# A change to a kernel

A Trainium2 kernel in raw Bass. Each change is traced through the code before it is run; then its result is given, and at the end why.

## The inputs

From the reference program:

~~~python
kernel_name = 'mk_xattn_seq_d4_seqx_r4_81c7d5'
~~~

The reference program's inputs, by name, type and shape:

~~~text
x: float32 [16, 256, 256]
ctx_1024: float32 [16, 77, 256]
itok_BxS2_4_31999: int32 [16, 77]
ctxb_2048x64: float32 [16, 77, 64]
L0_xattn_ln1_g: float32 [256]
L0_xattn_ln1_b: float32 [256]
L0_xattn_ln2_g: float32 [256]
L0_xattn_ln2_b: float32 [256]
L0_xattn_ln3_g: float32 [256]
L0_xattn_ln3_b: float32 [256]
L0_xattn_a1_wq: float32 [256, 256]
L0_xattn_a1_wk: float32 [256, 256]
L0_xattn_a1_wv: float32 [256, 256]
L0_xattn_a1_wo: float32 [256, 256]
L0_xattn_a1_bo: float32 [256]
L0_xattn_a2_wq: float32 [256, 256]
L0_xattn_a2_wk: float32 [256, 256]
L0_xattn_a2_wv: float32 [256, 256]
L0_xattn_a2_wo: float32 [256, 256]
L0_xattn_a2_bo: float32 [256]
L0_xattn_ff_w1: float32 [256, 2048]
L0_xattn_ff_b1: float32 [2048]
L0_xattn_ff_w2: float32 [1024, 256]
L0_xattn_ff_b2: float32 [256]
L0_xattn_d_q1: float32 [1]
L0_xattn_d_k1: float32 [1]
L0_xattn_d_v1: float32 [1]
L0_xattn_d_w1: float32 [1]
L0_xattn_d_q2: float32 [1]
L0_xattn_d_k2: float32 [1]
L0_xattn_d_v2: float32 [1]
L0_xattn_d_w2: float32 [1]
L1_xattn_sa_norm_w: float32 [256]
L1_xattn_sa_wq: float32 [256, 256]
L1_xattn_sa_wk: float32 [256, 256]
L1_xattn_sa_wv: float32 [256, 256]
L1_xattn_sa_wo: float32 [256, 256]
L1_xattn_ca_norm_w: float32 [256]
L1_xattn_ca_wq: float32 [256, 256]
L1_xattn_ca_wk: float32 [256, 256]
L1_xattn_ca_wv: float32 [256, 256]
L1_xattn_ca_wo: float32 [256, 256]
L1_xattn_mlp_norm_w: float32 [256]
L1_xattn_w_gate: float32 [256, 1024]
L1_xattn_w_up: float32 [256, 1024]
L1_xattn_w_down: float32 [1024, 256]
L2_xattn_A: float32 [64, 64]
L2_xattn_Bmat: float32 [256, 64]
L2_xattn_Cmat: float32 [64, 256]
L2_xattn_W_in: float32 [256, 256]
L2_xattn_b_in: float32 [256]
L2_xattn_W_qkv: float32 [768, 256]
L2_xattn_b_qkv: float32 [768]
L2_xattn_W_o: float32 [256, 256]
L2_xattn_b_o: float32 [256]
L2_xattn_W_prog: float32 [256, 64]
L2_xattn_b_prog: float32 [256]
L2_xattn_g1: float32 [256]
L2_xattn_beta1: float32 [256]
L2_xattn_g2: float32 [256]
L2_xattn_beta2: float32 [256]
L3_xattn_Wq: float32 [256, 256]
L3_xattn_Wkv: float32 [256, 512]
L3_xattn_Wfc: float32 [256, 256]
L3_xattn_bfc: float32 [256]
L3_xattn_gamma: float32 [256]
L3_xattn_beta: float32 [256]
~~~

## The kernel

This version passes the check below. Parts that the changes do not touch are left out, as marked.

~~~python
from contextlib import ExitStack
import concourse.bass as bass
import concourse.mybir as mybir
from concourse.alu_op_type import AluOpType as ALU
ACT = mybir.ActivationFunctionType
F32 = mybir.dt.float32
BF16 = mybir.dt.bfloat16
X = mybir.AxisListType.X
P = 128
BATCH, TOKENS, D = 16, 256, 256
CTX = 77
KT = D // P
TT = TOKENS // P
STREAMS = 3
TWO = 2
HID = 1024
# ... lines 17 to 27 stand in the diff
FFB = 2 * len(COLS)
NCOLS = FFB + 2 * MT
# ... lines 30 to 35 left out
        self.wq, self.wk, self.wv, self.wo, self.ln, self.next = wq, wk, wv, wo, ln, nxt
        self.dh = D // heads
        self.nk = TOKENS if self_attn else CTX
        self.nkt = TT if self_attn else 1
        self.units = [(0, 0), (0, 1), (1, 0), (1, 1)] if self_attn else [(0, 0), (1, 0)]
        self.kp = P if self_attn else CTX
        self.score_parts = [(half, tile, i) for half in range(1 if heads == 8 else KT) for tile in range(self.nkt) for i in range(2)]
        self.halves = 1 if heads == 8 else KT
ATTENTIONS = [
# ... lines 45 to 50 left out
A1, A2, SA, CA, MH = ATTENTIONS
# ... lines 52 to 54 left out
RESIDUAL_BIAS = {"ln1": "a1_bo", "ln2": "a2_bo", "ln3": "ff_b2", "lnq": "b_o", "lnu": "b_prog"}
BEFORE = {"ln2": "a1", "ln3": "a2", "sa_n": "geglu", "ca_n": "sa", "mlp_n": "ca", "lnq": "swiglu", "lnu": "mh"}
class Plan:
    def __init__(self):
        self.us, self.after, self.fills = {}, {}, {}
    def add(self, engine, kind, what, part, p, us, *after, fills=()):
        task = (engine, kind, what, part, p)
        self.us[task], self.after[task], self.fills[task] = us, [t for t in after if t], fills
        return task
    def order(self):
        followers = {t: [] for t in self.us}
        missing = {}
        for t, before in self.after.items():
# ... lines 68 to 72 left out
        while todo:
            t = todo.pop()
            rest[t] = self.us[t] + max([HOP + rest[f] for f in followers[t]], default=0.0)
            for b in set(self.after[t]):
# ... lines 77 to 83 stand in the diff
        ready = [t for t in self.us if not missing[t]]
        soonest = {t: 0.0 for t in ready}
# ... lines 86 to 127 left out
        self.end = end
# ... lines 129 to 131 left out
def plan():
    work = Plan()
    context = {}
    def earlier(p, *task):
        return (*task, p - STREAMS) if p >= STREAMS else None
    def norm(name, p, *before):
# ... lines 138 to 142 left out
        bias = work.add("pool", "bias", name, 0, p, 1.25, x, used) if name in RESIDUAL_BIAS else None
        used = earlier(p, "tensor", "drive", None, 0) if name == "ln1" else None
        x = work.add("tensor", "norm", name, 0, p, 0.55, x, used,
                     fills=[((name, p), 1, ("scalar", "norm", name, 0, p))])
# ... lines 147 to 150 left out
    def project(a, p, hT, reader, what, us, *before):
        full = work.add("tensor", what, a, 0, p, 1.85, hT,
                        fills=[((what[0], a.name, p), 1, (reader, what, a, 0, p))])
        return work.add(reader, what, a, 0, p, us, full, *before)
    def quantised(a, p, hT, bias):
        q = project(a, p, hT, "vector", "queries", 1.05, earlier(p, "scalar", "store", None, 0) if a is A1 else None)
        q = work.add("pool", "spread", a, "q", p, 1.05, q)
        if a.self_attn:
            k = project(a, p, hT, "vector", "keys", 1.05)
            v = work.add("pool", "zeros", a, 0, p, 1.0, earlier(p, "tensor", "weigh", CA, (KT - 1, 0)))
            v = project(a, p, hT, "vector", "values", 1.6, q, v)
            k = work.add("pool", "spread", a, "k", p, 2.1, k)
        else:
            k = work.add("pool", "spread", a, "k", p, 0.8, context[a, "keys"],
                         earlier(p, "tensor", "scores", A2, (len(A2.units) - 1, 1)))
            v = work.add("vector", "values", a, 0, p, 0.35, context[a, "values"], ("tensor", "weigh", A1, 1, p))
        turned, evacuated, weighed, o = {}, [], None, []
        for u, (ft, qt) in enumerate(a.units):
            for i in range(2):
                reader = ("scalar", "exps", a, (u, i), p) if a.self_attn else ("vector", "maxima", a, (u, i), p)
                s = work.add("tensor", "scores", a, (u, i), p, 0.5, q, k, turned.get(2 * u + i - RING),
                             fills=[(("s", a.name, u, i, p), 2, reader)])
                e = work.add("vector", "maxima", a, (u, i), p, 1.75 if a.self_attn else 1.7, s)
                e = work.add("scalar", "exps", a, (u, i), p, 3.1 if a.self_attn else 0.75, e)
# ... lines 175 to 185 stand in the diff
                evacuated = []
                o.append(work.add("scalar", "outputs", a, ft, p, 0.5, weighed))
        return out(a, p, bias, *o)
    def soft(a, p, hT, bias):
        q = project(a, p, hT, "scalar", "queries", 1.15 if a.heads == 16 else 0.75)
# ... lines 191 to 197 left out
        weighed, o = {}, []
        for half in range(a.halves):
            m = []
            for part in a.score_parts:
                if part[0] == half:
                    s = work.add("tensor", "scores", a, part, p, 0.85 if a.self_attn else 0.75, q, k,
                                 fills=[(("s", a.name, part, p), 2, ("vector", "maxima", a, part, p))])
                    m.append(work.add("vector", "maxima", a, part, p, 1.25 if a.self_attn else 1.0, s))
            t = work.add("tensor", "turn_max", a, half, p, 0.5 if a.halves == 2 else 1.0, *m,
                         fills=[(("t", a.name, half, p), 1, ("vector", "shift", a, half, p))])
            t = work.add("vector", "shift", a, half, p, 1.0, t)
            for kt in range(a.nkt):
                e = []
                for i in range(2):
                    s = work.add("tensor", "scores_t", a, (half, kt, i), p, 0.85 if a.halves == 2 else 2.1, t,
                                 fills=[(("st", a.name, half, kt, i, p), 2, ("scalar", "exps", a, (half, kt, i), p))])
# ... lines 214 to 216 left out
                for ft in [half] if a.halves == 2 else range(KT):
                    weighed[ft, kt] = work.add("tensor", "weigh", a, (ft, kt), p, 1.3, *e, v,
                                               weighed.get((ft, kt - 1)),
                                               fills=[] if kt else [(("o", a.name, ft, p), 1, ("vector", "outputs", a, ft, p))])
# ... lines 221 to 223 left out
    def mlp(name, p, hT, bias):
        acts = []
        for m in range(MT):
            f = work.add("tensor", "hidden", name, m, p, 1.85, hT, fills=[(("f", name, m, p), 1, ("vector", "hidden", name, m, p))])
            g = work.add("scalar", "hidden", name, m, p, 0.5, f, acts[m - 4] if m >= 4 else None)
            acts.append(work.add("vector", "hidden", name, m, p, 0.4, g, *acts[-1:]))
        y = work.add("tensor", "down", name, 0, p, 7.4, acts[-1], fills=[(("y", name, p), 1, ("vector", "residual", name, 0, p))])
        return work.add("vector", "residual", name, 0, p, 0.7, y, bias)
    def context_of(a, p, *before):
        before = list(before)
# ... lines 234 to 239 stand in the diff
        else:
            keys_used, values_used = ("pool", "spread", A2, "k", p), ("scalar", "values", CA, 0, p)
        for what, reader, used in (("keys", "vector" if a.quant else "scalar", keys_used),
                                   ("values", "scalar" if a is CA else "vector", values_used)):
            full = work.add("tensor", "context_" + what, a, 0, p, 0.95, used, *before,
                            fills=[((what[0], a.name, p), 1, (reader, "context_" + what, a, 0, p))])
            before.append(full)
            context[a, what] = work.add(reader, "context_" + what, a, 0, p, 0.6, full)
    for p in range(BATCH):
        context_of(A2, p)
# ... lines 250 to 256 stand in the diff
        x = mlp("geglu", p, *norm("ln3", p, x))
# ... lines 258 to 264 stand in the diff
        context_of(MH, p, work.add("scalar", "norm", "lnc", 0, p, 0.6, c))
        x = mlp("swiglu", p, *norm("mlp_n", p, x))
        x = soft(MH, p, *norm("lnq", p, x))
        h, bias = norm("lnu", p, x)
        u = work.add("tensor", "drive", None, 0, p, 1.0, h, fills=[(("u", p), 1, ("scalar", "drive", None, 0, p))])
# ... lines 270 to 272 left out
def plan3():
    work = Plan()
    units = [(ft, g) for ft in range(KT) for g in range(4)]
    def earlier(b, *task):
        return (*task, b - TWO) if b >= TWO else None
    for b in range(BATCH):
        def add(engine, kind, part, us, *after, fills=()):
            return work.add(engine, kind, None, part, b, us, *after,
                            fills=[(key, 1, (e, k, None, n, b)) for key, e, k, n in fills])
# ... lines 282 to 296 left out
        for u, (ft, g) in enumerate(units):
# ... lines 298 to 317 left out
ORDER, ORDER3 = PLAN.order(), PLAN3.order()
FF1, FF2 = 4096, 8192
class Signal:
    def __init__(self, nc, ctx, name, counts, by=1):
# ... lines 322 to 324 left out
    def next(self, key):
        self.n += 1
        self.counts[key] = self.n
        return self.sem, self.by
    def at(self, key):
        return self.sem, self.by * self.counts.get(key, 1)
# ... lines 331 to 335 left out
        self.work, self.psum, self.signals, self.n = work, psum, signals, 0
    def tile(self, key):
        return self.psum[:, self.work.banks[key][0], :]
# ... lines 339 to 341 left out
    def filled(self, key):
        self.n += 1
        self.jobs[key] = self.n
        return self.full, 1
    def at(self, key):
        return self.full, self.jobs.get(key, 1)
    def released(self, key, signal, result):
        self.releases[key] = (signal.name, result)
        return signal.next(result)
# ... lines 351 to 354 left out
def build(nc, t, counts):
    with ExitStack() as ctx:
        def sb(name, shape, dt=F32):
            return ctx.enter_context(nc.sbuf_tensor(name, shape, dt))
        signals = {}
        def sig(name, by=1):
            signals[name] = Signal(nc, ctx, name, counts, by)
            return signals[name]
# ... lines 363 to 368 left out
        identb = sb("identb", [P, P], BF16)
# ... lines 370 to 381 left out
        x_res = [sb(f"x_res{p}", [P, TT, D]) for p in range(STREAMS)] * BATCH
# ... lines 383 to 390 left out
        vc = sb("vc", [CTX, STREAMS, D])
        ctxT = sb("ctxT", [P, STREAMS, KT, CTX])
        ctok = [sb(f"ctok{p}", [CTX, D]) for p in range(STREAMS)] * BATCH
        st = [sb(f"st{p}", [P, TT, 6]) for p in range(2 * STREAMS)]
        mv = [sb(f"mv{p}", [P, TT, 2]) for p in range(2 * STREAMS)]
# ... lines 396 to 402 stand in the diff
        G = free0[:, 4096:8192].rearrange("p (b t) -> p b t", b=BATCH)
        w3 = free0[:, 8192:10240]
        rows3 = rows[:, 0:3, :]
        def area(p, first, size):
            return work_[p][:, first:first + size]
        def tiles(flat, n):
            return flat.rearrange("p (f t) -> p f t", f=n)
# ... lines 410 to 422 left out
        def qx(p):
            return area(p, 1024, 1024).rearrange("p (j f t) -> p j f t", j=2, f=KT)
        def rc(p):
            return tiles(area(p, 2048, 512), KT)
        def tn(p):
            return tiles(area(p, 2560, 512), KT)
# ... lines 429 to 440 stand in the diff
            return tiles(area(p, 3072, 2048), MT)
# ... lines 442 to 448 stand in the diff
            c = 2 * COLS.index(name) + ft
            return cols[:, c:c + 1]
        def row(name):
            return rows[:, ROWS.index(name), :]
        setup_in = ctx.enter_context(nc.semaphore("setup_in"))
        w1_in = ctx.enter_context(nc.semaphore("w1_in"))
        w2_in = ctx.enter_context(nc.semaphore("w2_in"))
        w0_in = [ctx.enter_context(nc.semaphore(f"w0_in{n}")) for n in range(3)]
        consts = ctx.enter_context(nc.semaphore("consts"))
        cmask = ctx.enter_context(nc.semaphore("cmask"))
        setup_v = ctx.enter_context(nc.semaphore("setup_v"))
        setup_t = ctx.enter_context(nc.semaphore("setup_t"))
        setup_a = ctx.enter_context(nc.semaphore("setup_a"))
        passed = ctx.enter_context(nc.semaphore("passed"))
        banks = Banks(nc, ctx, "", counts, psum, signals, PLAN)
        x_loaded = [sig(f"x_loaded{p}", 16) for p in range(STREAMS)]
# ... lines 465 to 470 stand in the diff
        xhat_ready = sig("xhat_ready")
        hT_ready = sig("hT_ready")
# ... lines 473 to 477 left out
        max_ready = sig("max_ready")
        exp_done = sig("exp_done")
# ... lines 480 to 486 stand in the diff
        gate_ready = sig("gate_ready")
        act_ready = sig("act_ready")
# ... lines 489 to 491 left out
        weighed = sig("weighed")
# ... lines 493 to 495 left out
        q_ready_v, kT_ready_v, v_ready_v = sig("q_ready_v"), sig("kT_ready_v"), sig("v_ready_v")
# ... lines 497 to 508 left out
        with nc.Block() as block:
            @block.sync
            def _(eng):
# ... lines 512 to 514 left out
                eng.dma_start(area(0, 1024, 640), t["w_drive"]).then_inc(setup_in, 16)
                eng.wait_ge(cmask, 2)
                eng.dma_start(a_pad[0:STATE, 0:STATE], t["AT"]).then_inc(setup_in, 16)
                eng.dma_start(cw[:, :], t["cw"]).then_inc(setup_in, 16)
                eng.dma_start(w[0][:, 0:2048], t["w_l0"][:, 0:2048]).then_inc(w0_in[0], 16)
# ... lines 520 to 536 stand in the diff
                eng.memset(ident[:, :], 0.0).then_inc(cmask, 1)
                eng.memset(identb[:, :], 0.0).then_inc(cmask, 1)
                eng.memset(mask16[:, :], 1.0).then_inc(cmask, 1)
                eng.memset(onesp[:, :], 1.0).then_inc(cmask, 1)
                eng.memset(half[:, :], -0.5).then_inc(consts, 1)
                eng.wait_ge(cmask, 5)
                for m in (ident, identb):
                    eng.affine_select(out=m[:, :], in_=m[:, :], compare_op=ALU.not_equal, fill=1.0, base=0,
                                      pattern=[[-1, P]], channel_multiplier=1).then_inc(consts, 1)
# ... lines 546 to 548 left out
                eng.affine_select(out=mask16[:, :], in_=mask16[:, :], compare_op=ALU.is_ge, fill=0.0, base=15,
                                  pattern=[[16, 8]], channel_multiplier=-1).then_inc(cmask, 1)
# ... lines 551 to 563 stand in the diff
                    if p < STREAMS:
                        return
# ... lines 566 to 568 left out
                def rstds(name, n, p):
                    q, n, tt = (STREAMS + p % STREAMS, CTX, 1) if name == "lnc" else (p % STREAMS, P, TT)
                    eng.wait_ge(*moments.at(("ms", name, p)))
                    eng.tensor_tensor(rstd[q][0:n, 0:tt], ms[q][0:n, 0:tt], half[0:n, 0:tt], ALU.pow) \
                        .then_inc(*rstd_ready.next((name, p)))
                def bias(name, n, p):
                    eng.wait_ge(*xhat_ready.at((name, p)))
                    r = bcast(row(RESIDUAL_BIAS[name]).unsqueeze(1), [P, TT, D])
                    eng.tensor_tensor(x_res[p][:, :, :], x_res[p][:, :, :], r, ALU.add).then_inc(*bias_added.next((name, p)))
                def spread(a, what, p):
                    if what == "q":
# ... lines 580 to 583 left out
                        eng.tensor_scalar(qB(p), temp("q", p), -MAGIC, 1.0, ALU.add, ALU.mult).then_inc(*qB_ready.next((a.name, p)))
# ... lines 585 to 588 left out
                    else:
                        src = kc[:, p % STREAMS, :, :].rearrange("p a b -> p (a b)")
                        if p >= STREAMS:
                            eng.wait_ge(*banks.at(("s", A2.name, len(A2.units) - 1, 1, p - STREAMS)))
# ... lines 593 to 596 left out
                def probs(a, part, p):
                    u, i = part
                    e = e_part(a, u, i, p).rearrange("p (c n) -> p c n", n=CTX)
                    eng.wait_ge(*norm_step.at(("p", a.name, u, i, p)))
                    eng.tensor_tensor(e, e, bcast(rsum[:, stat(p, u, i), :].unsqueeze(2), [P, 8, CTX]), ALU.mult) \
# ... lines 602 to 610 stand in the diff
            @block.tensor
            def _(eng):
                eng.wait_ge(setup_in, 96)
                wd = area(0, 1024, 640)
# ... lines 615 to 617 left out
                                   wd[:, 512 + k * STATE:512 + (k + 1) * STATE], start=(k == 0), stop=(k == KT - 1))
                for k in range(KT):
# ... lines 620 to 626 stand in the diff
                def ready(key, *needs):
                    take_bank(eng, banks, key, *needs)
                def norm(name, n, p):
                    if name == "lnc":
# ... lines 631 to 635 left out
                        mm.then_inc(*banks.filled(key))
# ... lines 637 to 722 left out
                def turn_max(a, half, p):
# ... lines 724 to 729 left out
                    mm.then_inc(*banks.filled(key))
                def scores_t(a, part, p):
                    half, kt, i = part
# ... lines 733 to 735 left out
                    for j in range(2):
                        for r in range(2):
# ... lines 738 to 741 left out
                                mm = eng.matmul(out, sel[g, :], tn(p)[g, j, :], start=False, stop=True)
                            else:
# ... lines 744 to 769 stand in the diff
                    key = ("o", a.name, ft, p)
                    needs = [(exp_done, (a.name, ft if a.heads == 16 else 0, kt, i, p)) for i in range(2)]
                    if not ft and not kt:
                        needs.append((v_ready_v if a is MH else v_ready, (a.name, p)))
                    if kt:
                        for i in range(2):
                            eng.wait_ge(*exp_done.at((a.name, ft, kt, i, p)))
                    else:
                        ready(key, *needs)
                    for j in range(2):
                        for c in range(4):
                            n = 2 * (ft * a.nkt + kt if a.heads == 16 else 0) + c // 2
                            slot = 2 * (c % 2) + (ft if a is MH else j)
# ... lines 783 to 796 left out
                def hidden(name, m, p):
# ... lines 798 to 808 left out
                    mm.then_inc(*banks.filled(key))
                def down(name, n, p):
# ... lines 811 to 819 left out
                    mm.then_inc(*banks.filled(key))
                def drive(a, n, p):
                    key = ("u", p)
                    ready(key, (hT_ready, ("lnu", p)))
                    for k in range(KT):
                        mm = eng.matmul(banks.tile(key)[0:STATE, 0:TOKENS], wb[:, k, :], hT[p][:, k, :],
# ... lines 826 to 832 stand in the diff
                    steps[kind](a, n, p)
            @block.vector
            def _(eng):
# ... lines 836 to 840 left out
                eng.tensor_tensor(qs[:, :, 4:5], sv[:, :, 0:1], sv[:, :, 1:2], ALU.mult).then_inc(setup_v, 1)
                eng.tensor_tensor(qs[:, :, 5:6], sv[:, :, 2:3], sv[:, :, 3:4], ALU.mult).then_inc(setup_v, 1)
                eng.wait_ge(setup_v, 4)
                eng.tensor_scalar(qs[:, :, 4:5], qs[:, :, 4:5], float(A1.dh) ** -0.5, None, ALU.mult).then_inc(setup_v, 1)
                eng.wait_ge(cmask, 7)
                eng.wait_ge(consts, 3)
# ... lines 847 to 858 left out
                def moments_of(name, _, p):
                    q, n, tt, src, dst = norm_tiles(name, p)
# ... lines 861 to 1009 left out
                        eng.transpose(turned, banks.tile(key)[:, TOKENS:2 * TOKENS]).then_inc(*rc_ready.next(("turned", a.name, ft, p)))
# ... lines 1011 to 1020 left out
                    eng.transpose(wide, banks.tile(key)).then_inc(*banks.released(key, rc_ready, ("turned", a.name, ft, p)))
# ... lines 1022 to 1033 left out
                def probs(a, part, p):
# ... lines 1035 to 1038 left out
                    if a is A2:
                        eng.tensor_reduce(sums[:, r, mine], e_part(a, u, i, p).rearrange("p (c n) -> p c n", n=CTX), X, ALU.add) \
                            .then_inc(*norm_step.next(("sum", *key)))
                        eng.wait_ge(*norm_step.at(("sum", *key)))
                    eng.reciprocal(rden[:, r, mine], sums[:, r, mine]).then_inc(*norm_step.next(("den", *key)))
                    eng.wait_ge(*norm_step.at(("den", *key)))
                    eng.tensor_scalar(rsum[:, r, mine], rden[:, r, mine], qs[:, ATTENTIONS.index(a), 3:4], None, ALU.mult) \
                        .then_inc(*norm_step.next(("p", *key)))
                    if a is A2:
                        return
                    eng.wait_ge(*norm_step.at(("p", *key)))
                    for h in range(4):
                        e = e_part(a, u, i, p)[:, h * TOKENS:(h + 1) * TOKENS]
                        ins = eng.tensor_scalar(e, e, rsum[:, r, h:h + 1], 255.0, ALU.mult, ALU.min)
                    ins.then_inc(*norm_step.next(("up", *key)))
                def round_off(a, part, p):
# ... lines 1055 to 1061 stand in the diff
                    key = ("y", name, p)
                    eng.wait_ge(*banks.at(key))
# ... lines 1064 to 1066 left out
                    eng.tensor_tensor(x, x, banks.tile(key), ALU.add).then_inc(*banks.released(key, res_ready, (name, p)))
                def hidden(name, m, p):
# ... lines 1069 to 1076 left out
                    ins.then_inc(*banks.released(key, act_ready, (name, m, p)))
                steps = {"moments": moments_of, "normalise": normalise, "context_keys": context_keys,
# ... lines 1079 to 1084 left out
            def _(eng):
# ... lines 1086 to 1136 left out
                def keys(a, n, p):
                    key = ("k", a.name, p)
                    eng.wait_ge(*banks.at(key))
                    for j in range(2):
                        eng.activation(kx(a, p)[:, j, :, :].rearrange("p f t -> p (f t)"), banks.tile(key), ACT.Identity,
                                       bias=par[:, 4 + j:5 + j], scale=par[:, j:j + 1]) \
                            .then_inc(*banks.released(key, kT_ready, (a.name, p) if j else (a.name, p, 0)))
                def queries(a, n, p):
                    key = ("q", a.name, p)
                    eng.wait_ge(*banks.at(key))
                    for j in range(2):
                        if a is MH:
                            ins = eng.activation(qT(p)[:, j, :], banks.tile(key)[:, j * TOKENS:(j + 1) * TOKENS], ACT.Identity,
                                                 bias=bqs[:, j:j + 1], scale=float(a.dh) ** -0.5)
# ... lines 1151 to 1154 left out
                def values(a, n, p):
# ... lines 1156 to 1165 left out
                def exps(a, u, p):
# ... lines 1167 to 1171 left out
                    e = e_part(a, u, i, p)
                    if a is A2:
                        eng.activation(e, e, ACT.Exp, scale=qs[:, ATTENTIONS.index(a), 4:5]).then_inc(*exp_done.next((a.name, u, i, p)))
                        return
                    key = ("s", a.name, u, i, p)
                    s = banks.pair(key).rearrange("p r (j n) -> p (r j) n", j=2)
                    for h in range(4):
                        ins = eng.activation(e[:, h * TOKENS:(h + 1) * TOKENS], s[:, h, :], ACT.Exp,
                                             bias=nbias[:, r, h:h + 1], scale=qs[:, ATTENTIONS.index(a), 4:5],
                                             accum_out=sums[:, r, h:h + 1])
                    ins.then_inc(*banks.released(key, exp_done, (a.name, u, i, p)))
                def soft_exps(a, part, p):
                    half, kt, i = part
# ... lines 1185 to 1187 left out
                    if n >= RING:
                        f, t_ = divmod((n - RING) // 2, a.nkt)
                        if t_ == a.nkt - 1:
                            eng.wait_ge(*banks.at(("o", a.name, f, p)))
                        else:
# ... lines 1193 to 1214 stand in the diff
                    eng.activation(oT[p][:, ft, :], banks.tile(key)[:, 0:TOKENS], ACT.Identity,
                                   scale=qs[:, ATTENTIONS.index(a), 5:6]) \
                        .then_inc(*banks.released(key, oT_ready, (a.name, ft, p)))
                def hidden(name, m, p):
# ... lines 1219 to 1222 left out
                    if name == "geglu":
                        c = FFB + MT + m
                        ins = eng.activation(gate(m, p), banks.tile(key)[:, TOKENS:2 * TOKENS], ACT.Gelu,
                                             bias=cols[:, c:c + 1])
# ... lines 1227 to 1229 left out
                def drive(a, n, p):
                    key = ("u", p)
                    eng.wait_ge(*banks.at(key))
                    eng.activation(uT(p), banks.tile(key)[0:STATE, 0:TOKENS], ACT.Identity, bias=bb[:, 0:1]) \
                        .then_inc(*banks.released(key, uT_ready, p))
                def store(a, n, p):
                    eng.wait_ge(*uT_ready.at(p))
                    eng.dma_start(drive_all[p], uT(p)).then_inc(*u_stored[p % STREAMS].next(p))
                    eng.wait_ge(*bias_added.at(("lnu", p)))
                    eng.dma_start(res_all[p], x_res[p][:, :, :]).then_inc(*r_stored[p % STREAMS].next(p))
# ... lines 1240 to 1246 stand in the diff
                for p in range(BATCH - STREAMS, BATCH):
                    eng.wait_ge(*r_stored[p % STREAMS].at(p))
                    eng.wait_ge(*u_stored[p % STREAMS].at(p))
        drive_in = ctx.enter_context(nc.semaphore("drive_in"))
        probs_in = ctx.enter_context(nc.semaphore("probs_in"))
        late_in = ctx.enter_context(nc.semaphore("late_in"))
        zeroed = ctx.enter_context(nc.semaphore("zeroed"))
        blank = ctx.enter_context(nc.semaphore("blank"))
        mean_step = ctx.enter_context(nc.semaphore("mean_step"))
        probs_spread = ctx.enter_context(nc.semaphore("probs_spread"))
        au_done = ctx.enter_context(nc.semaphore("au_done"))
        ag_done = ctx.enter_context(nc.semaphore("ag_done"))
        g_ready = ctx.enter_context(nc.semaphore("g_ready"))
# ... lines 1260 to 1315 left out
        stored = [sig(f"stored{p}", 16) for p in range(TWO)]
# ... lines 1317 to 1402 left out
                def ready(key, *needs):
                    take_bank(eng, banks3, key, *needs)
# ... lines 1405 to 1427 left out
                def turn(_, n, b):
                    key = ("decT", b)
                    ready(key, (dec_ready, b))
                    for ft in range(KT):
                        for tt in range(TT):
                            c = (ft * TT + tt) * P
                            mm = eng.transpose(banks3.tile(key)[:, c:c + P], dec[b][:, tt, ft * P:(ft + 1) * P], ident[:, :])
                    mm.then_inc(*banks3.filled(key))
# ... lines 1436 to 1546 left out
                def turn(_, n, b):
                    key = ("decT", b)
                    eng.wait_ge(*banks3.at(key))
                    if b >= TWO:
                        eng.wait_ge(*banks3.at(("q", b - TWO)))
                    eng.activation(hT[b % TWO][:, :, :].rearrange("p a b -> p (a b)"), banks3.tile(key), ACT.Copy) \
                        .then_inc(*banks3.released(key, decT_ready, b))
# ... lines 1554 to 1625 left out
def kernel(**inputs):
# ... lines 1627 to 1630 left out
    def program(counts):
        nc = bacc.Bacc("TRN2", target_bir_lowering=False, num_devices=1, dynamic_dma_scratch_size=1024)
        t = {n[3:]: nc.dram_tensor(n, a.shape, F32, kind="ExternalInput").ap() for n, a in arrays.items()}
        t["res"] = nc.dram_tensor("res", (BATCH // 2, 2, P, TT, D), F32).ap()
# ... lines 1635 to 1644 left out
~~~

## The check

Each version is built for the chip and then run in the instruction-level simulator with its race detector on. The run must end, and the outputs must be finite and agree with the reference within bounds. A version can fail by a data race, a semaphore race, a deadlock, NaN or inf, wrong values, a read of memory that it has not written, or a refusal by the build. The simulator fills memory that was never written with NaN and refuses most reads of bytes that still belong to an earlier tile.

## Change 1, to the kernel above

~~~diff
--- before.py
+++ after.py
@@ -17,11 +17,9 @@
 MT = HID // P
 STATE = 64
 MAGIC = 1.5 * 2.0 ** 23
-OFFSET = 16384
-MAGIC16 = MAGIC + OFFSET
-U16 = mybir.dt.uint16
 RING = 3
 LAG = 3.0
+TURN, LAND = 2.5, 2.5
 HOP = 0.15
 COLS = ["ln1_g", "ln1_b", "ln2_g", "ln2_b", "ln3_g", "ln3_b", "sa_w", "ca_w", "mlp_w",
         "g1", "beta1", "g2", "beta2", "b_q", "b_k", "b_in"]
@@ -77,7 +75,7 @@
                 left[b] -= 1
                 if not left[b]:
                     todo.append(b)
-        end, free = {}, {"tensor": 0.0, "vector": 0.0, "scalar": 0.0, "pool": 0.0, "clock": 0.0}
+        end, free = {}, {"tensor": 0.0, "vector": 0.0, "scalar": 0.0, "pool": 0.0, "sync": 0.0, "clock": 0.0}
         order, holder = {e: [] for e in free}, [None] * 8
         self.banks, self.prior = {}, {}
         at = {t: n for n, t in enumerate(sorted(self.us, key=lambda t: -rest[t]))}
@@ -175,11 +173,10 @@
                 e = work.add("vector", "probs", a, (u, i), p, 2.1 if a.self_attn else 1.4, e)
                 if not a.self_attn:
                     e = work.add("pool", "probs", a, (u, i), p, 1.25, e)
-                e = work.add("pool" if a.self_attn else "vector", "round", a, (u, i), p, 2.05 if a.self_attn else 0.45, e)
-                turned[2 * u + i] = work.add("tensor", "turn", a, (u, i), p, 0.85, e,
-                                        fills=[(("t", a.name, u, i, p), 1, ("scalar", "evacuate", a, (u, i), p))])
-                evacuated.append(work.add("scalar", "evacuate", a, (u, i), p, 1.1, turned[2 * u + i],
-                                          weighed if a.self_attn else None, v if a.self_attn else None))
+                e = work.add("pool" if a.self_attn else "vector", "round", a, (u, i), p, 2.05 if a.self_attn else 1.0, e)
+                turned[2 * u + i] = work.add("sync", "turn", a, (u, i), p, TURN, e,
+                                             weighed if a.self_attn else None, v if a.self_attn else None)
+                evacuated.append(turned[2 * u + i])
             if qt or not a.self_attn:
                 weighed = work.add("tensor", "weigh", a, ft, p, 0.9 if a.self_attn else 0.5, *evacuated, v,
                                    fills=[(("o", a.name, ft, p), 1, ("scalar", "outputs", a, ft, p))])
@@ -234,6 +231,7 @@
         if a is A2:
             keys_used, values_used = earlier(p, "tensor", "scores_t", MH, (0, 0, 1)), earlier(p, "tensor", "weigh", MH, (1, 0))
             before = [earlier(p, "tensor", "context_" + what, MH, 0) for what in ("keys", "values")]
+            before = [work.add("clock", "loaded", "ctx", 0, p, LAND, work.add("sync", "load", "ctx", 0, p, 0.3, *before))]
             before.append(("scalar", "store", None, 0, p - STREAMS - 1) if p > STREAMS else None)
         elif a is CA:
             keys_used, values_used = earlier(p, "tensor", "scores_t", CA, (1, 0, 1)), ("vector", "values", A2, 0, p)
@@ -250,7 +248,9 @@
         late = [work.add("clock", "lag", None, 0, p, LAG * p) if 0 < p < STREAMS else None]
         late += [("tensor", "context_" + what, MH, 0, p - STREAMS - 1) for what in ("keys", "values") if p > STREAMS]
         late.append(("scalar", "store", None, 0, p - STREAMS - 1) if p > STREAMS else None)
-        x = work.add("clock", "load", None, 0, p, 5.5, earlier(p, "scalar", "store", None, 0))
+        x = work.add("clock", "stored", None, 0, p, LAND, earlier(p, "scalar", "store", None, 0)) if p >= STREAMS else None
+        x = work.add("sync", "load", "x", 0, p, 0.3, x)
+        x = work.add("clock", "loaded", "x", 0, p, LAND, x)
         x = quantised(A1, p, *norm("ln1", p, *late, x))
         x = quantised(A2, p, *norm("ln2", p, x))
         context_of(CA, p)
@@ -258,7 +258,9 @@
         x = soft(SA, p, *norm("sa_n", p, x))
         x = soft(CA, p, *norm("ca_n", p, x))
         used = [("tensor", "context_" + what, CA, 0, p) for what in ("keys", "values")]
-        c = work.add("vector", "moments", "lnc", 0, p, 0.5, earlier(p, "tensor", "norm", "lnc", 0), *late)
+        c = work.add("sync", "load", "tok", 0, p, 0.3, earlier(p, "tensor", "norm", "lnc", 0))
+        c = work.add("clock", "loaded", "tok", 0, p, LAND, c)
+        c = work.add("vector", "moments", "lnc", 0, p, 0.5, c, *late)
         c = work.add("pool", "rstd", "lnc", 0, p, 0.7, c)
         c = work.add("vector", "normalise", "lnc", 0, p, 0.4, c)
         c = work.add("tensor", "norm", "lnc", 0, p, 0.3, c, *used, fills=[(("lnc", p), 1, ("scalar", "norm", "lnc", 0, p))])
@@ -396,7 +398,6 @@
         ms = [sb(f"ms{p}", [P, TT]) for p in range(2 * STREAMS)]
         rstd = [sb(f"rstd{p}", [P, TT]) for p in range(2 * STREAMS)]
         nmax, nbias, sums, rsum, rden = (sb(n, [P, STREAMS * RING, 8]) for n in ("nmax", "nbias", "sums", "rsum", "rden"))
-        offset = sb("offset", [P, 1])
         inv = sb("inv", [P, STREAMS, KT, 16])
         free0 = w[0]
         S = free0[:, 0:4096].rearrange("p (b t) -> p b t", b=BATCH)
@@ -429,12 +430,19 @@
         def e_part(a, u, i, p):
             n = (2 * u + i) % RING
             return area(p, 1024 + 1024 * n, 1024 if a is A1 else 8 * CTX)
+        def rounded_part(a, u, i, p):
+            n = (2 * u + i) % RING
+            return area(p, 1024 + 1024 * n, 512).bitcast(BF16)
+        def part_slot(u, i, p):
+            return p % STREAMS * RING + (2 * u + i) % RING
         def vpadb(p):
             return vpad[p][:, :, :, :].rearrange("p k h d -> p (k h d)").bitcast(BF16).rearrange("p (k h d) -> p k h d", k=TT, h=16)
         def temp(what, p):
             return area(p, 4096 + 512 * "qkv".index(what), 512)
         def ptb(p):
             return tiles(area(p, 4096, 2048).bitcast(BF16), 16)
+        def ptb2(p):
+            return tiles(area(p, 4096, 2048).bitcast(BF16), 32)
         def pt(n, p):
             return area(p, 3072 + 1024 * (n % RING), 1024)
         def actT(p):
@@ -442,7 +450,7 @@
         def gate(m, p):
             return area(p, 1024 + 256 * (m % 4), TOKENS)
         def stat(p, u, i):
-            return p % STREAMS * RING + (2 * u + i) % RING
+            return part_slot(u, i, p)
         def weight(a, off, n=D):
             return w[a.src][:, off:off + KT * n].rearrange("p (k n) -> p k n", k=KT)
         def col(name, ft):
@@ -465,6 +473,7 @@
         tok_loaded = [sig(f"tok_loaded{p}", 16) for p in range(STREAMS)]
         c_loaded = [sig(f"c_loaded{p}", 16) for p in range(STREAMS)]
         r_stored = [sig(f"r_stored{p}", 16) for p in range(STREAMS)]
+        turned = [sig(f"turned{n}", 16) for n in range(STREAMS * RING)]
         u_stored = [sig(f"u_stored{p}", 16) for p in range(STREAMS)]
         moments = sig("moments")
         rstd_ready = sig("rstd_ready")
@@ -480,7 +489,6 @@
         norm_step = sig("norm_step")
         probs_ready_v, probs_ready_p = sig("probs_ready_v"), sig("probs_ready_p")
         pt_ready_v = sig("pt_ready_v")
-        pt_ready_a = sig("pt_ready_a")
         oT_ready = sig("oT_ready")
         bias_added = sig("bias_added")
         res_ready = sig("res_ready")
@@ -520,17 +528,38 @@
                 x_all = t["x"].rearrange("s b p t d -> (s b) p t d")
                 ctxT_all = t["ctxT"]
                 ctx_all = t["ctx"]
-                for b in range(BATCH):
-                    if b >= STREAMS:
-                        eng.wait_ge(*banks.at(("lnc", b - STREAMS)))
-                    eng.dma_start(ctok[b][:, :], ctx_all[b]).then_inc(*tok_loaded[b % STREAMS].next(b))
-                    if b >= STREAMS:
-                        eng.wait_ge(*banks.at(("v", "mh", b - STREAMS)))
-                    eng.dma_start(ctxT[:, b % STREAMS, :, :].rearrange("p b c -> p (b c)"), ctxT_all[b]) \
-                        .then_inc(*c_loaded[b % STREAMS].next(b))
-                    if b >= STREAMS:
-                        eng.wait_ge(*r_stored[b % STREAMS].at(b - STREAMS))
-                    eng.dma_start(x_res[b][:, :, :], x_all[b]).then_inc(*x_loaded[b % STREAMS].next(b))
+                def load(what, n, b):
+                    if what == "tok":
+                        if b >= STREAMS:
+                            eng.wait_ge(*banks.at(("lnc", b - STREAMS)))
+                        eng.dma_start(ctok[b][:, :], ctx_all[b]).then_inc(*tok_loaded[b % STREAMS].next(b))
+                    elif what == "ctx":
+                        if b >= STREAMS:
+                            eng.wait_ge(*banks.at(("v", "mh", b - STREAMS)))
+                        eng.dma_start(ctxT[:, b % STREAMS, :, :].rearrange("p b c -> p (b c)"), ctxT_all[b]) \
+                            .then_inc(*c_loaded[b % STREAMS].next(b))
+                    else:
+                        if b >= STREAMS:
+                            eng.wait_ge(*r_stored[b % STREAMS].at(b - STREAMS))
+                        eng.dma_start(x_res[b][:, :, :], x_all[b]).then_inc(*x_loaded[b % STREAMS].next(b))
+                def turn(a, part, p):
+                    u, i = part
+                    ft, tile = a.units[u]
+                    if a is A1 and ft:
+                        eng.wait_ge(*banks.at(("o", a.name, 0, p)))
+                    elif a is A1:
+                        eng.wait_ge(*v_ready_v.at((a.name, p)))
+                    else:
+                        eng.wait_ge(*banks.at(("o", A1.name, KT - 1, p)))
+                    eng.wait_ge(*(probs_ready_p if a is A1 else probs_ready_v).at((a.name, u, i, p)))
+                    if a is A1:
+                        dst = ptb(p)[:, 8 * i:8 * i + 8, tile * P:(tile + 1) * P]
+                    else:
+                        dst = ptb2(p)[:, 16 * ft + 8 * i:16 * ft + 8 * i + 8, :]
+                    eng.dma_start(dst, rounded_part(a, u, i, p), transpose=True).then_inc(*turned[part_slot(u, i, p)].next((a.name, u, i, p)))
+                steps = {"load": load, "turn": turn}
+                for kind, a, n, p in ORDER["sync"]:
+                    steps[kind](a, n, p)
             @block.gpsimd
             def _(eng):
                 eng.memset(a_pad[:, :], 0.0).then_inc(cmask, 1)
@@ -551,13 +580,12 @@
                 for p in range(STREAMS):
                     eng.memset(vpad[p][:, :, :, :], 1.0).then_inc(cmask, 1)
                     eng.memset(nmp[p][:, :, :, :], 0.0).then_inc(consts, 1)
-                eng.memset(offset[:, :], -float(OFFSET)).then_inc(consts, 1)
                 eng.wait_ge(cmask, 7 + STREAMS)
-                eng.wait_ge(consts, 4 + STREAMS)
+                eng.wait_ge(consts, 3 + STREAMS)
                 for p in range(STREAMS):
                     eng.memset(vpad[p][:, :, 0::2, 0:16], 0.0).then_inc(consts, 1)
                     eng.memset(vpad[p][:, :, 1::2, 16:32], 0.0).then_inc(consts, 1)
-                eng.wait_ge(consts, 4 + 3 * STREAMS)
+                eng.wait_ge(consts, 3 + 3 * STREAMS)
                 eng.wait_ge(setup_in, 96)
                 eng.wait_ge(setup_v, 11)
                 def zeros(a, n, p):
@@ -602,9 +630,9 @@
                         .then_inc(*probs_ready_p.next((a.name, u, i, p)))
                 def round_off(a, part, p):
                     u, i = part
-                    e = e_part(a, u, i, p)
                     eng.wait_ge(*norm_step.at(("up", a.name, u, i, p)))
-                    eng.tensor_scalar(e, e, 1.0, MAGIC16, ALU.mult, ALU.add).then_inc(*probs_ready_p.next((a.name, u, i, p)))
+                    eng.tensor_scalar(rounded_part(a, u, i, p), e_part(a, u, i, p), MAGIC, -MAGIC, ALU.add, ALU.add) \
+                        .then_inc(*probs_ready_p.next((a.name, u, i, p)))
                 steps = {"rstd": rstds, "bias": bias, "zeros": zeros, "spread": spread, "probs": probs, "round": round_off}
                 for kind, a, n, p in ORDER["pool"]:
                     steps[kind](a, n, p)
@@ -620,7 +648,7 @@
                     mm = eng.matmul(psum[0:STATE, 1, 0:1], wd[:, 512 + k * STATE:512 + (k + 1) * STATE],
                                     col("b_in", k), start=(k == 0), stop=(k == KT - 1))
                 mm.then_inc(setup_t, 1)
-                eng.wait_ge(consts, 4 + 3 * STREAMS)
+                eng.wait_ge(consts, 3 + 3 * STREAMS)
                 eng.wait_ge(setup_v, 1)
                 eng.wait_ge(setup_a, 2)
                 eng.wait_ge(w0_in[0], 16)
@@ -744,26 +772,24 @@
                                 mm = eng.matmul(out, kx(a, p)[g, j, half, kt * P:kt * P + a.kp], qx(p)[g, j, half, :],
                                                 start=True, stop=True)
                     mm.then_inc(*banks.filled(key))
-                def turn(a, part, p):
-                    u, i = part
-                    key = ("t", a.name, u, i, p)
-                    ready(key, (probs_ready_p if a is A1 else probs_ready_v, (a.name, u, i, p)))
-                    low = e_part(a, u, i, p).bitcast(BF16).rearrange("p (n b) -> p n b", b=2)[:, :, 0]
-                    for n in range(8):
-                        c = n * P if a is A1 else (4 * (n // 4) + 2 * (n % 2) + n // 2 % 2) * CTX
-                        mm = eng.transpose(banks.tile(key).bitcast(BF16)[0:a.kp, n * P:(n + 1) * P], low[:, c:c + a.kp], identb[:, :])
-                    mm.then_inc(*banks.filled(key))
                 def weigh(a, ft, p):
                     if not a.quant:
                         return soft_weigh(a, ft, p)
                     key = ("o", a.name, ft, p)
-                    ready(key, (pt_ready_a, (a.name, 2 * ft + 1 if a is A1 else ft, 1, p)), *([] if ft else [(v_ready_v, (a.name, p))]))
+                    for u in ((2 * ft, 2 * ft + 1) if a is A1 else (ft,)):
+                        for i in range(2):
+                            eng.wait_ge(*turned[part_slot(u, i, p)].at((a.name, u, i, p)))
+                    ready(key, *([] if ft else [(v_ready_v, (a.name, p))]))
                     for n in range(2 * a.nkt):
                         for c in range(4):
                             h, kt = c * 2 + n // a.nkt, n % a.nkt
-                            slot = 2 * h + kt if a is A1 else 8 * ft + h
+                            if a is A1:
+                                weights = ptb(p)[:, 2 * h + kt, :]
+                            else:
+                                tile = 16 * ft + 4 * c + n
+                                weights = ptb2(p)[0:CTX, tile:tile + 3:2, :]
                             mm = eng.matmul(banks.tile(key)[32 * c:32 * c + 32, 0:TOKENS], vpadb(p)[0:a.kp, kt, ft * 8 + h, 32 * (h % 2):32 * (h % 2) + 32],
-                                            ptb(p)[0:a.kp, slot, :], start=(n == 0), stop=(n == 2 * a.nkt - 1))
+                                            weights, start=(n == 0), stop=(n == 2 * a.nkt - 1))
                     mm.then_inc(*banks.filled(key))
                 def soft_weigh(a, part, p):
                     ft, kt = part
@@ -826,7 +852,7 @@
                                         start=(k == 0), stop=(k == KT - 1))
                     mm.then_inc(*banks.filled(key))
                 steps = {"norm": norm, "context_keys": context_keys, "context_values": context_values, "keys": keys,
-                         "queries": queries, "values": values, "scores": scores, "turn": turn, "turn_max": turn_max,
+                         "queries": queries, "values": values, "scores": scores, "turn_max": turn_max,
                          "scores_t": scores_t, "weigh": weigh,
                          "out": out, "hidden": hidden, "down": down, "drive": drive}
                 for kind, a, n, p in ORDER["tensor"]:
@@ -1055,7 +1081,11 @@
                     u, i = part
                     e = e_part(a, u, i, p)
                     eng.wait_ge(*probs_ready_p.at((a.name, u, i, p)))
-                    eng.tensor_scalar(e, e, 255.0, MAGIC16, ALU.min, ALU.add).then_inc(*probs_ready_v.next((a.name, u, i, p)))
+                    eng.tensor_scalar(e, e, 255.0, MAGIC, ALU.min, ALU.add).then_inc(*norm_step.next(("up", a.name, u, i, p)))
+                    eng.wait_ge(*norm_step.at(("up", a.name, u, i, p)))
+                    eng.tensor_scalar(rounded_part(a, u, i, p).rearrange("p (c n) -> p c n", n=P)[:, :, 0:CTX],
+                                      e.rearrange("p (c n) -> p c n", n=CTX), -MAGIC, None, ALU.add) \
+                        .then_inc(*probs_ready_v.next((a.name, u, i, p)))
                 def residual(name, n, p):
                     norm_name = {"geglu": "ln3", "swiglu": "mlp_n"}.get(name) or \
                         [a.ln for a in ATTENTIONS if a.name == name][0]
@@ -1193,22 +1223,6 @@
                             eng.wait_ge(*weighed.at((a.name, f, t_, p)))
                     eng.activation(pt(n, p)[0:a.kp, :], banks.pair(key)[0:a.kp, :, :].rearrange("p r n -> p (r n)"), ACT.Exp) \
                         .then_inc(*banks.released(key, exp_done, (a.name, half, kt, i, p)))
-                def evacuate(a, part, p):
-                    u, i = part
-                    ft, tile = a.units[u]
-                    if ft and a is A1:
-                        eng.wait_ge(*banks.at(("o", a.name, 0, p)))
-                    elif a is A1:
-                        eng.wait_ge(*v_ready_v.at((a.name, p)))
-                    key = ("t", a.name, u, i, p)
-                    eng.wait_ge(*banks.at(key))
-                    if a is A1:
-                        dst = ptb(p)[:, 8 * i:8 * i + 8, tile * P:(tile + 1) * P]
-                    else:
-                        dst = ptb(p)[0:CTX, 8 * ft + 4 * i:8 * ft + 4 * i + 4, :].rearrange("p s (q n) -> p (s q) n", q=TT)
-                    eng.activation(dst, banks.tile(key).bitcast(U16)[0:a.kp, :].rearrange("p (s q) -> p s q", s=8), ACT.Identity,
-                                   bias=offset[0:a.kp, :]) \
-                        .then_inc(*banks.released(key, pt_ready_a, (a.name, u, i, p)))
                 def outputs(a, ft, p):
                     key = ("o", a.name, ft, p)
                     eng.wait_ge(*banks.at(key))
@@ -1240,7 +1254,7 @@
                 drive_all = t["drive"].rearrange("s b p t -> (s b) p t")
                 res_all = t["res"].rearrange("s b p t d -> (s b) p t d")
                 steps = {"norm": norm, "context_keys": context_keys, "context_values": context_values, "keys": keys,
-                         "queries": queries, "values": values, "exps": exps, "evacuate": evacuate, "outputs": outputs,
+                         "queries": queries, "values": values, "exps": exps, "outputs": outputs,
                          "hidden": hidden, "drive": drive, "store": store}
                 for kind, a, n, p in ORDER["scalar"]:
                     steps[kind](a, n, p)
~~~

### Trace

1. Hunks in order.
 - Constants: `OFFSET`, `MAGIC16` and `U16` go; `TURN, LAND` arrive.
 - `order`: a "sync" engine is added.
 - `quantised`: "turn" moves from tensor to sync and "evacuate" is deleted.
 - `context_of` and the main loop: loads become sync tasks with a "loaded" clock task.
 - `offset` tile removed.
 - `rounded_part` and `ptb2` added over the `work_` areas, and `part_slot` as an index.
 - Nine `turned` semaphores added; `pt_ready_a` removed.
 - Sync block: `load` and `turn` driven by `ORDER["sync"]`; `turn` is a transposing DMA.
 - Pool: `consts` counts 4 become 3; `round_off` writes bf16.
 - Tensor: `turn` removed; `weigh` waits on `turned` and indexes `ptb2` for A2.
 - Vector: `round_off` becomes two steps.
 - Scalar: `evacuate` removed.

2. `consts` count. Before: `half` 1, two `affine_select` 2, `nmp` 3, `offset` 1, `vpad` 6, total 13 = 4 + 3·3. Now 12 = 3 + 3·3, and the intermediate count is 6 = 3 + 3. The three printed edits match, and the vector's `eng.wait_ge(consts, 3)` stays reachable. A scalar wait on `consts` would stand in left-out lines, and nothing printed shows one.

3. Is the new DMA legal? The Trainium skill asks for HWDGE, 2-byte data, an SBUF destination, partitions in multiples of 16 and 32-byte alignment. The issuer is `block.sync`, the dtype is BF16, and both sides have 128 partitions. `area(p, 1024 + 1024 * n, 512).bitcast(BF16)` is [128, 1024]. The A1 destination `[:, 8 * i:8 * i + 8, tile * P:(tile + 1) * P]` is [128, 8, 128], with starts at multiples of 256 bytes. Element counts agree at 1024 per partition. Whether the builder takes a three-dimensional destination is not shown, so some risk of refusal remains.

4. Are the A2 tile indices still the same heads? The old column source was `4 * (n // 4) + 2 * (n % 2) + n // 2 % 2`, so head hh of a part and query tile q came from block 4(hh//2) + 2q + hh%2. The new one is `tile = 16 * ft + 4 * c + n`, with h = 2c + n. For c=3, n=1: h=7, i=1, hh=3, blocks 8 + 4 + 2q + 1 = 13 + 2q. The code gives 13 and 15 through `tile:tile+3:2`. This agrees. For A1, slot 2h + kt is unchanged.

5. Unwritten bytes in the A2 source? The vector writes columns 0:77 of each 128-column block, and the DMA reads all 1024. The first step writes `e` over 616 fp32 words, more than the 512 words read, so every byte has a writer. Rows 77 to 127 of the result are not read, since `weigh` takes `ptb2(p)[0:CTX, ...]`.

6. In-place narrowing. For A2, element (c, n) is read at byte 308c + 4n and written at 256c + 2n, so one ascending pass is safe. The Trainium skill warns that in 2×_2P mode the second half is written while the first is being read. Here writes from byte 1024 would meet unread first-half bytes up to 1232. That is a chip hazard, and whether the simulator models it is not shown. The pool version reads 4k and writes 2k in one ascending stream.

7. Sync queue deadlock? For A1, `turn` waits for `v_ready_v` or the bank of ("o", A1, 0). The plan lists `v` and `weighed` as its predecessors. A2 waits for ("o", A1, 1), which precedes A2's queries through `out`. The loads' waits (lnc bank, v of mh, `r_stored`) have plan predecessors lnc norm, `context_values` of MH, and the store. No cycle shows.

8. Reuse of the ring slots. `rounded_part` and `e_part` share n = (2u + i) % 3. For A1, p=0: part 0 (u0, i0) uses words 1024 to 2047; parts 1 and 2 use the next two slots; part 3 (u1, i1) returns to words 1024 to 2047. The DMA of part 0 reads words 1024 to 1535. Part 3's writer is the scalar `eng.activation(e[:, h * TOKENS:(h + 1) * TOKENS], s[:, h, :], ACT.Exp, ...)`. Does anything make that write follow the DMA's read?

9. Formerly the read was a tensor `eng.transpose`. The plan put `scores` of part 3 behind `turned.get(2 * u + i - RING)` on the same tensor queue. Matmuls complete in program order, so the filled "s" bank also proved that the transpose had read the slot. Now the plan predecessor is ("sync", "turn", ...), which orders only the lists. Real order needs a semaphore from the DMA.

10. The DMA's only increment is `.then_inc(*turned[part_slot(u, i, p)].next((a.name, u, i, p)))`. The diff's only wait on that array is in `weigh`. The bodies of `scores` and the head of `exps` are left out, but they are unchanged and the `turned` array did not exist before, so they cannot wait on it. The printed `turned` in the vector block is a transpose destination, and the one in `quantised` is a plan dictionary. An old wait on `pt_ready_a` cannot remain either, since that name is gone.

11. Could `weigh` supply the order indirectly? `weigh` for ft=0 needs u = 0 and 1, both values of i, hence parts 0 to 3. It runs after part 3 has been exponentiated, rounded and turned, so it cannot precede part 3's `exps`. No other completion stands behind part 0's DMA before that write. The read of part 0 and the write of part 3 are unordered.

12. Middle and last trips. Part 6 reuses slot 0 after part 3. `weigh` of ft=0 does wait for part 3, so part 6 is covered if its `scores` stand behind that `weigh` on the tensor queue. A2 has four parts, and part 3 again rewrites slot 0 while part 0's DMA is unguarded. The gap occurs for every p.

13. Semaphore side effect. `turned[0]` goes to 16 with part 0 and 32 with part 3. Part 3's DMA is issued without a wait for part 0's completion, so increments of both can meet the wait for 16. The Trainium skill warns of two DMAs in flight on one semaphore. This arises after the `exps` write of step 8, because part 3 is turned only after being written.

14. Weighing. Indices, counts and load order close. The missing release of the ring slot is present on every schedule, starting with A1 at p=0, part 3. The shared semaphore comes later, and refusal of the DMA shape is only possible. The forecast is a data race on `work_` between the transposing DMA's read and the next `exps` write.

Verdict before the run: it fails with a data race (chance of passing: 10 in 100).

### Result

The version failed with a data race.

~~~text
RaceCondition: Single-core race (core 0)
WRITE(work0) without proper synchronization with prior op READ(work0) which is Pool instruction #40, but this WRITE is only synchronized with Pool instructions through #36.
Prior Instruction I-784 :  PL TensorScalarPtr wait:S[norm_step]>=5 out=[dt.bfloat16@work0_set+2048:[[12288, 128], [1, 1024]]] in=[dt.float32@work0_set+1024:[[6144, 128], [1, 1024]], 12582912, -12582912] op0=AluOpType.add reverse0=False op1=AluOpType.add reverse1=False apply_transpose=False is_tensor_scalar_addr=False is_scalar_tensor_tensor=False is_tensor_tensor_scan=False negate_second_output=False  update:S[probs_ready_p]++1
Current Instruction I-22252 : ACT Activation wait:S[max_ready]>=4 out=[dt.float32@work0_set+1024:[[6144, 128], [1, 256]], dt.float32@sums_set:[[72, 128], [1, 1]]] in=[dt.float32@psum_set:[[4096, 128], [1, 256]], dt.float32@nbias_set:[[72, 128], [1, 1]], dt.float32@qs_set+4:[[12, 128], [1, 1]], 0] func=ActivationFunctionType.Exp 
~~~

## Trying a fix

Steps 8 to 12 found the missing slot release. I-784, Pool #40, is part 0's `round_off`, whose read on `work0` feeds the unguarded DMA; I-22252 is part 3's `exps`. Waiting on `turned` before `scores` closes both reads, for A1 and A2.

~~~diff
--- before.py
+++ after.py
@@ -857,4 +857,7 @@
                          "out": out, "hidden": hidden, "down": down, "drive": drive}
                 for kind, a, n, p in ORDER["tensor"]:
+                    if kind == "scores" and a.quant and 2 * n[0] + n[1] >= RING:
+                        u, i = divmod(2 * n[0] + n[1] - RING, 2)
+                        eng.wait_ge(*turned[part_slot(u, i, p)].at((a.name, u, i, p)))
                     steps[kind](a, n, p)
             @block.vector
~~~

The new wait follows an edge the plan already has, so it should add no cycle. Round, DMA, `scores`, `maxima` and `exps` then form one chain, and part 3's increments of `turned` come after those counted for part 0, which also closes step 13. The left-out `maxima` likely waits for its bank. Remaining risks are the DMA's three-dimensional layout and the in-place narrowing of step 6. Chance of passing: 77 in 100.

The patched version stopped with an error in the simulator.

~~~text
RuntimeError: an output partially overlaps an input of the same instruction, and the vector engine reads the input through two read interfaces, one per half of the outermost free dim longer than 1 (contiguous dims merged, first half rounded up): one half would read bytes that the other half writes, or that it has itself already written. Use disjoint tensors, an exact alias, or a layout in which each half of the output overlaps only the same half of the input and every byte is written after it is read.
~~~

### A second try, on top of the first

The race no longer shows; a fault that it hid does, the one of step 6. The message names no instruction, but the A2 `round_off` on the vector engine fits. Its input, 616 contiguous fp32 words, splits at byte 1232; its output, eight blocks 256 bytes apart, splits at block 4, byte 1024. Output bytes 1024 to 1231 belong to the second half and are first-half input. Change 1 set this off by putting `rounded_part` at the start of `e_part`. A repair needs disjoint operands. With A2's `e_part` at the end of its 1024-word slot, input starts at byte 1632: blocks 0 to 5 write below 1434, and blocks 6 and 7 write 1536 to 1945 while reading from 3480. The second write covers input of blocks 0 and 1, so it waits.

~~~diff
--- before.py
+++ after.py
@@ -430,5 +430,5 @@
         def e_part(a, u, i, p):
             n = (2 * u + i) % RING
-            return area(p, 1024 + 1024 * n, 1024 if a is A1 else 8 * CTX)
+            return area(p, 1024 + 1024 * n, 1024) if a is A1 else area(p, 1432 + 1024 * n, 8 * CTX)
         def rounded_part(a, u, i, p):
             n = (2 * u + i) % RING
@@ -1087,6 +1087,10 @@
                     eng.tensor_scalar(e, e, 255.0, MAGIC, ALU.min, ALU.add).then_inc(*norm_step.next(("up", a.name, u, i, p)))
                     eng.wait_ge(*norm_step.at(("up", a.name, u, i, p)))
-                    eng.tensor_scalar(rounded_part(a, u, i, p).rearrange("p (c n) -> p c n", n=P)[:, :, 0:CTX],
-                                      e.rearrange("p (c n) -> p c n", n=CTX), -MAGIC, None, ALU.add) \
+                    src = e.rearrange("p (c n) -> p c n", n=CTX)
+                    dst = rounded_part(a, u, i, p).rearrange("p (c n) -> p c n", n=P)
+                    eng.tensor_scalar(dst[:, 0:6, 0:CTX], src[:, 0:6, :], -MAGIC, None, ALU.add) \
+                        .then_inc(*norm_step.next(("low", a.name, u, i, p)))
+                    eng.wait_ge(*norm_step.at(("low", a.name, u, i, p)))
+                    eng.tensor_scalar(dst[:, 6:8, 0:CTX], src[:, 6:8, :], -MAGIC, None, ALU.add) \
                         .then_inc(*probs_ready_v.next((a.name, u, i, p)))
                 def residual(name, n, p):
~~~

Both narrowing instructions now have disjoint operands, and the wait orders the overwrite after the first read. Each slot ends at its old bound, 4096 for the last. Gap columns that A2 no longer writes were written by A1's `round_off` in the same slot, so the DMA reads no blank bytes. The left-out `maxima` likely writes through `e_part`; if not, values go wrong. The layout of the transposing DMA is still unproved. Chance of passing: 76 in 100.

The patched version passed the check.

The run confirms that both faults are gone and the DMA's layout agrees; the patched version was not run on a chip. The patch cures them. Waiting before `scores`, not at the slot's first write, gives up overlap of A1's `scores` and `maxima` with the transpose. "Output bytes 1024 to 1231" is false: block 4 writes 1024 to 1177, the rest is gap. "A repair needs disjoint operands" is also false: the message allows an exact alias too, or an overlap of each half of the output with only the same half of the input where every byte is written after it is read. That `maxima` uses its bank and `e_part` rested on left-out lines.

## Why change 1 failed

In the kernel before the change, tensor `turn` waited on `probs_ready_p` and then read the slot. `scores` of part 3 stood behind that `turn` on the tensor queue, so a filled "s" bank proved both the rounding and the transpose's read done. An edge in the plan orders only the lists; across engines a semaphore must carry it. A chip would be exposed too, since unsynchronized access by independent engines is a real hazard there, though no chip run is shown.

The second rule: when an instruction may read its input as two halves at once, an ascending order of addresses does not make a partial overlap safe. Each half of the output has to stay clear of the other half's input, and where it overlaps its own half's input, every byte must be written after it is read. The old `round_off` met this by an exact alias, writing `e` over `e`.

The trace in hindsight. The forecast of a data race was right. Steps 8 to 11 decided it: slot 0 returns at part 3, and the tensor-queue order left with `turn`. Step 14 names the wrong pair, "the transposing DMA's read and the next `exps` write": the message's reader is `round_off` on Pool. Step 9 likewise traced only the transpose's read, although that `turn` also carried the wait on `probs_ready_p`. The unguarded DMA read is also in the code, but the message does not report it.

The first try's run answers step 6: the simulator does refuse the vector's in-place narrowing, so the failing version held a second fault, which step 14 leaves out. The builds settle step 3's doubt. Step 13's increments were unordered in the failing version; in the patched version part 3's come after those counted for part 0, which is safe.

To carry over. When a reader of a reused slot moves from one engine's queue to another engine or to a DMA, list every order its old place implied, including the wait on the producer it carried. Then check that the slot's next writer still waits for each earlier reader, not only the moved one. Where the vector engine also narrows a tile in place, check the overlap by halves as well, not only by one ascending pass.
